# A change to a kernel

A Trainium2 kernel in raw Bass. Each change is traced through the code before it is run; then its result is given, and at the end why.

## The inputs

From the reference program:

~~~python
kernel_name = 'mk_vit_tower_cls_d1_tok_img1024_r4_167cc9'
~~~

The reference program's inputs, by name, type and shape:

~~~text
x: float32 [32, 3, 96, 96]
cls_tok: float32 [1, 1, 256]
L0_tok_W: float32 [768, 256]
L0_tok_b: float32 [256]
L0_tok_cls_token: float32 [1, 1, 256]
L0_tok_pos_emb: float32 [37, 256]
L0_attn_qkv_w: float32 [768, 256]
L0_attn_qkv_b: float32 [768]
L0_attn_o_w: float32 [256, 256]
L0_attn_o_b: float32 [256]
L0_attn_q_norm_w: float32 [16]
L0_attn_q_norm_b: float32 [16]
L0_attn_k_norm_w: float32 [16]
L0_attn_k_norm_b: float32 [16]
L0_ffn_w_gate: int32 [768, 256]
L0_ffn_w_up: int32 [768, 256]
L0_ffn_w_down: int32 [256, 768]
~~~

## The kernel

This version passes the check below. Parts that the changes do not touch are left out, as marked.

~~~python
from contextlib import ExitStack
import concourse.bass as bass
from concourse import mybir
from concourse.alu_op_type import AluOpType as ALU
ACT = mybir.ActivationFunctionType
F32 = mybir.dt.float32
F16 = mybir.dt.float16
I32 = mybir.dt.int32
AX = mybir.AxisListType
P = 128
BANK = 512
IMAGES, CH, SIDE, PATCH = 32, 3, 96, 16
GRID = SIDE // PATCH
EMB = 256
KE = EMB // P
TOK = GRID * GRID + 2
FEAT = CH * PATCH * PATCH
KF = FEAT // P
HALF = PATCH // 2
GI = 3
GT = GI * TOK
NG = -(-IMAGES // GI)
LAST_ROWS = (IMAGES - GI * (NG - 1)) * TOK
XIMG = 16
XROWS = XIMG * GRID
# ... lines 26 to 33 stand in the diff
NCH = NG // CG
LN_EPS = 1e-5
RSQRT_MAGIC = float(0x5F3759DF)
NEWTON_TURNS = 3
NEWTON_OPS = 3 * NEWTON_TURNS + 1
QUANT = 1.0 / 127.0
XSCALE = 2.0 ** 11
HSCALE = 2.0 ** -3
class Group:
    def __init__(self, i, c):
        self.n = 2 * i + c
        self.buf = c % 2
        self.turn = i + c // 2
        self.real = not isinstance(self.n, int) or 0 <= self.n < NG
def positive(n):
    return not isinstance(n, int) or n > 0
def vit_kernel(nc, x, cls_tok, w_emb, b_emb, cls_token, pos_emb, qkv_w, qkv_b, o_w, o_b,
               qn_w, qn_b, kn_w, kn_b, w_gate, w_up, w_down, out):
    with ExitStack() as ctx:
        def sb(name, shape, dt=F32):
            return ctx.enter_context(nc.sbuf_tensor(name, shape, dt))
        def sem(name):
            return ctx.enter_context(nc.semaphore(name))
        ident = sb("ident", [P, P])
        ident16 = sb("ident16", [P, P], F16)
        xrow = sb("xrow", [P, XTILES, CH, PATCH, GRID, PATCH])
        xcut = sb("xcut", [P, CH, 2, GRID, HALF * PATCH])
        xpt = sb("xpt", [P, KF, NG * GI, TOK])
        xs = sb("xs", [P, 2, KF, GT])
        wemb = sb("wemb", [P, CH, 2, EMB])
        wqkv_raw = sb("wqkv_raw", [P, QKV // P, EMB])
        wqkv = sb("wqkv", [P, KE, QKV])
        wo_raw = sb("wo_raw", [P, KE, EMB])
        wo = sb("wo", [P, KE, EMB])
        wmean = sb("wmean", [P, KE, 2 * HEADS])
        bqkv = sb("bqkv", [P, QKV])
        bmean = sb("bmean", [P, 2 * HEADS])
        bo = sb("bo", [P, EMB])
# ... lines 72 to 80 stand in the diff
        mv1 = sb("mv1", [P, 2, 2])
        ve1 = sb("ve1", [P, 2])
        rstd1 = sb("rstd1", [P, 2])
        xn1 = sb("xn1", [P, 2, EMB])
        x1t = sb("x1t", [P, 2, KE, GT])
        qk = sb("qk", [P, 2, 2 * EMB])
        sq = sb("sq", [P, 2 * EMB])
        ss = sb("ss", [P, 2, 2 * HEADS])
        ve_qk = sb("ve_qk", [P, 2 * HEADS])
        rstd_qk = sb("rstd_qk", [P, 2, 2 * HEADS])
        newton = sb("newton", [P, 2 * HEADS])
# ... lines 92 to 103 stand in the diff
        stats2 = sb("stats2", [P, 6])
        mv2 = sb("mv2", [P, 2])
        ve2 = sb("ve2", [P, 1])
        rstd2 = sb("rstd2", [P, 1])
        xn2 = sb("xn2", [P, EMB])
        x2hi = sb("x2hi", [P, KE, NG * GT], F16)
        x2lo = sb("x2lo", [P, KE, NG * GT], F16)
        wraw = xrow.rearrange("p t c a w b -> p t (c a w b)")[:, 0].bitcast(I32).rearrange("p (n e) -> p n e", n=3)
        w16 = sb("w16", [P, 3, MT * EMB], F16)
        wgt = sb("wgt", [P, KE, HID], F16)
        wut = sb("wut", [P, KE, HID], F16)
        wdt = sb("wdt", [P, MT, EMB], F16)
        sil = sb("sil", [P, 2, CG * GT])
# ... lines 117 to 125 stand in the diff
        rows_loaded, cols_loaded = sem("rows_loaded"), sem("cols_loaded")
        ident_zero, ident_ready, ident16_ready = sem("ident_zero"), sem("ident_ready"), sem("ident16_ready")
        rows_zeroed, xpt_zeroed, qm_zeroed = sem("rows_zeroed"), sem("xpt_zeroed"), sem("qm_zeroed")
        consts_ready, par_ready, tok_added, qkv_w_centred = sem("consts_ready"), sem("par_ready"), sem("tok_added"), sem("qkv_w_centred")
        means_done, bmeans_done, kln_ready = sem("means_done"), sem("bmeans_done"), sem("kln_ready")
        xcut_ready = sem("xcut_ready")
        xt_done, xt_evac_act, xt_evac_dve = sem("xt_done"), sem("xt_evac_act"), sem("xt_evac_dve")
        wt_done, wt_evac = sem("wt_done"), sem("wt_evac")
# ... lines 134 to 143 left out
        ve_qk_done, rstd_qk_done, qkn_done, qkt_evac = sem("ve_qk_done"), sem("rstd_qk_done"), sem("qkn_done"), sem("qkt_evac")
        max_done, sub_done, exp_done, sum_done = sem("max_done"), sem("sub_done"), sem("exp_done"), sem("sum_done")
        rsum_done, probs_ready, pt_evac, ot_evac = sem("rsum_done"), sem("probs_ready"), sem("pt_evac"), sem("ot_evac")
# ... lines 147 to 149 left out
        w16_ready, fwt_done, fwt_evac = sem("w16_ready"), sem("fwt_done"), sem("fwt_evac")
        gu_done, silu_done, hf_done = sem("gu_done"), sem("silu_done"), sem("hf_done")
        hhi_done, hlo_done, down_done = sem("hhi_done"), sem("hlo_done"), sem("down_done")
        y_ready, y_stored = sem("y_ready"), sem("y_stored")
# ... lines 154 to 172 stand in the diff
            x_dram = x.rearrange("b c (hp p1) w -> b hp c (p1 w)", p1=PATCH)
            xrow_flat = xrow.rearrange("p t c a w b -> p t c (a w b)")
            def load_x(t):
                for c in range(CH):
                    sp.dma_start(xrow_flat[0:XROWS, t, c], x_dram[t * XIMG:(t + 1) * XIMG, :, c]).then_inc(x_loaded[t], 16)
            load_x(0)
            sp.dma_start(wqkv_raw[:], qkv_w.rearrange("(t p) k -> p t k", p=P)).then_inc(wqkv_loaded, 16)
            sp.dma_start(wo_raw[:], o_w.rearrange("(t p) k -> p t k", p=P)).then_inc(wo_loaded, 16)
            w_dram = w_emb.rearrange("(h p c) e -> p h (c e)", h=2, p=P)
            for hh in range(2):
                sp.dma_start(wemb[:, :, hh, :], w_dram[:, hh].rearrange("p (c e) -> p c e", c=CH)).then_inc(wemb_loaded, 16)
            for n, v in enumerate((qn_w, qn_b, kn_w, kn_b)):
                sp.dma_start(lnp[:, n:n + 1], v.partition_broadcast(P // HD).rearrange("r (d a) -> r d a", a=1)).then_inc(cols_loaded, 16)
            load_x(1)
            sp.wait_ge(xcut_ready, KF)
            for n, w in enumerate((w_gate, w_up)):
                sp.dma_start(wraw[:, n].rearrange("p (t k) -> p t k", t=MT), w.rearrange("(t p) k -> p t k", p=P)).then_inc(ffn_loaded[n], 16)
            sp.dma_start(wraw[:, 2].rearrange("p (t k) -> p t k", t=KE), w_down.rearrange("(t p) k -> p t k", p=P)).then_inc(ffn_loaded[2], 16)
            def move_v(g):
# ... lines 192 to 194 left out
                sp.wait_ge(v_ready, count)
                sp.wait_ge(v2_free, count)
                for im in range(GI):
                    for hp in range(2):
# ... lines 199 to 205 stand in the diff
                sp.dma_start(out_rows[g * GT:g * GT + rows], h2[0:rows, g]).then_inc(y_stored, 16)
            sp.wait_ge(y_stored, 16 * NG)
        @block.gpsimd
        def _(pool):
            nc.gpsimd.memset(ident[:], 0.0).then_inc(ident_zero, 1)
            pool.wait_ge(ident_zero, 1)
            nc.gpsimd.affine_select(out=ident[:], in_=ident[:], compare_op=ALU.not_equal, fill=1.0, base=0,
                                    pattern=[[-1, P]], channel_multiplier=1).then_inc(ident_ready, 1)
            nc.gpsimd.memset(tok_pos[:], 0.0).then_inc(rows_zeroed, 1)
            nc.gpsimd.memset(xpt.rearrange("p k b t -> p k b t")[:, :, IMAGES:NG * GI, :], 0.0)
            nc.gpsimd.memset(xpt[:, :, 0:IMAGES, 0:2], 0.0).then_inc(xpt_zeroed, 1)
            nc.gpsimd.memset(mhalf[:], -0.5).then_inc(consts_ready, 1)
            nc.gpsimd.memset(qm[:], 0.0).then_inc(qm_zeroed, 1)
# ... lines 219 to 250 left out
            def norm_qk(g):
                if not g.real:
                    return
                pool.wait_ge(rstd_qk_done, g.n + 1)
                view = qk[0:GT, g.buf].rearrange("p (h d) -> p h d", d=HD)
                nc.gpsimd.tensor_tensor(view, view, rstd_qk[0:GT, g.buf].unsqueeze(2).to_broadcast([GT, 2 * HEADS, HD]),
                                        ALU.mult).then_inc(qkn_done, 1)
            def norm_probs(g):
# ... lines 259 to 261 left out
                view = prob[0:GT, g.buf].rearrange("p j h k -> p (j h) k")
                nc.gpsimd.tensor_tensor(view, view, rsum[0:GT, g.buf].unsqueeze(2).to_broadcast([GT, HEADS, TOK]),
                                        ALU.mult).then_inc(probs_ready, 1)
            pool.wait_ge(rows_loaded, 16 * (4 * GI + 2))
# ... lines 266 to 306 stand in the diff
            def embed(g):
                if not g.real:
# ... lines 309 to 315 stand in the diff
            def turn_xn1(g):
                if not g.real:
                    return
                pe.wait_ge(xn1_done, g.n + 1)
                for k in range(KE):
                    mm = pe.transpose(emb_ps[:, k * GT:(k + 1) * GT], xn1[0:GT, g.buf, k * P:(k + 1) * P], ident[0:GT, 0:GT])
                mm.then_inc(x1t_done, 1)
            def project_qkv(g):
# ... lines 324 to 326 left out
                if positive(g.n - 2):
                    pe.wait_ge(pt_evac, 2 * (g.n - 2))
                for k in range(KE):
                    pe.matmul(ptq_ps0[0:GT], x1t[:, g.buf, k], wqkv[:, k, 0:2 * EMB], start=(k == 0), stop=(k == KE - 1))
                for k in range(KE):
                    mm = pe.matmul(ptq_ps1[0:GT, 0:EMB], x1t[:, g.buf, k], wqkv[:, k, 2 * EMB:QKV], start=(k == 0), stop=(k == KE - 1))
                mm.then_inc(qkv_done, 1)
            def turn_qk(g):
# ... lines 335 to 337 left out
                if g.real and (not isinstance(g.n, int) or g.n + 1 < NG):
                    pe.wait_ge(x1t_evac, g.n + 2)
                for k in range(2 * KE):
                    mm = pe.transpose(emb_ps[:, k * GT:(k + 1) * GT], qk[0:GT, g.buf, k * P:(k + 1) * P], ident[0:GT, 0:GT])
                mm.then_inc(qkt_done, 1)
# ... lines 343 to 356 stand in the diff
                mm.then_inc(scores_done, 1)
            def turn_probs(g):
                if not g.real:
                    return
                pe.wait_ge(probs_ready, g.n + 1)
# ... lines 362 to 372 stand in the diff
                    return
                pe.wait_ge(pt_evac, 2 * (g.n + 1))
                pe.wait_ge(v_moved[g.buf], 16 * 2 * GI * (g.turn + 1))
                if positive(g.n):
# ... lines 377 to 386 stand in the diff
                    return
                pe.wait_ge(ot_evac, g.n + 1)
                for k in range(KE):
                    mm = pe.matmul(out_ps[0:GT, 0:EMB], ot[:, k], wo[:, k], start=(k == 0), stop=(k == KE - 1))
                mm.then_inc(o_done, 1)
            def turn_xn2(g):
# ... lines 393 to 395 left out
                for k in range(KE):
                    mm = pe.transpose(out_ps[:, k * GT:(k + 1) * GT], xn2[0:GT, k * P:(k + 1) * P], ident[0:GT, 0:GT])
                mm.then_inc(x2t_done, 1)
            def slot(i, s):
                embed(Group(i, s + 2))
                turn_probs(Group(i, s - 1))
                turn_xn2(Group(i, s - 2))
                scores(Group(i, s))
                turn_xn1(Group(i, s + 2))
                attend(Group(i, s - 1))
# ... lines 406 to 426 stand in the diff
            acc = (ptq_ps0, ptq_ps1, out_ps)
            def gate_up(c, m, groups):
                T = groups * GT
# ... lines 430 to 440 stand in the diff
            def down(c, m, groups):
                pe.wait_ge(hhi_done, c * MT + m + 1)
                pe.wait_ge(hlo_done, c * MT + m + 1)
                if m == 0 and positive(c):
                    pe.wait_ge(y_ready, c * CG)
                for q in range(groups):
                    for part in (hhi, hlo):
                        mm = pe.matmul(acc[q][0:GT, 0:EMB], part[:, m % 2, q * GT:(q + 1) * GT], wdt[:, m],
                                       start=(m == 0 and part is hhi), stop=(m == MT - 1 and part is hlo))
                mm.then_inc(down_done, 1)
            def chunk(c, groups):
                for m in range(MT):
# ... lines 453 to 455 left out
                down(c, MT - 1, groups)
            chunk(0, CG)
            with pe.Fori(1, NCH) as c:
                chunk(c, CG)
# ... lines 460 to 485 stand in the diff
            def load_xs(g):
                if not g.real:
                    return
                if positive(g.n - 1):
                    act.wait_ge(emb_done, g.n - 1)
                act.dma_start(xs[:, g.buf], xpt.rearrange("p k b t -> p k (b t)")[:, :, bass.ds(g.n * GT, GT)]).then_inc(xs_loaded[g.buf], 16)
            def evac_pt(g):
                if not g.real:
                    return
                if positive(g.n):
# ... lines 496 to 502 stand in the diff
                act.wait_ge(sub_done, g.n + 1)
                view = prob[0:GT, g.buf].rearrange("p j h k -> p (j h k)")
                nc.scalar.activation(view, view, ACT.Exp, scale=float(HD) ** -0.5).then_inc(exp_done, 1)
            def evac_ot(g):
# ... lines 507 to 511 left out
                nc.scalar.copy(ot[:], out_ps[:, 0:KE * GT].rearrange("p (k t) -> p k t", k=KE)).then_inc(ot_evac, 1)
            def evac_x1t(g):
# ... lines 514 to 516 left out
                nc.scalar.copy(x1t[:, g.buf], emb_ps[:, 0:KE * GT].rearrange("p (k t) -> p k t", k=KE)).then_inc(x1t_evac, 1)
            def evac_qkt(g):
                if not g.real:
# ... lines 520 to 532 stand in the diff
                if not g.real:
                    return
                act.wait_ge(qk_ready, g.n + 1)
                if positive(g.n):
                    act.wait_ge(ss_done, g.n)
                nc.scalar.activation(sq[0:GT], qk[0:GT, g.buf], ACT.Square).then_inc(sq_done, 1)
            def high_x2(g):
# ... lines 540 to 542 left out
                nc.scalar.copy(x2hi[:, :, bass.ds(g.n * GT, GT)], out_ps[:, 0:KE * GT].rearrange("p (k t) -> p k t", k=KE)).then_inc(x2hi_done, 1)
            def slot(i, s):
                evac_pt(Group(i, s - 1))
                high_x2(Group(i, s - 2))
                evac_x1t(Group(i, s + 2))
                exponentials(Group(i, s))
                evac_ot(Group(i, s - 1))
# ... lines 550 to 572 stand in the diff
                    n = c * MT + m
                    act.wait_ge(gu_done, n + 1)
                    if positive(n - 1):
                        act.wait_ge(hf_done, n - 1)
                    nc.scalar.activation(sil[:, m % 2, 0:T], score_ps[:, m % 2, 0:T], ACT.Silu, scale=QUANT / XSCALE).then_inc(silu_done, 1)
# ... lines 578 to 580 left out
                    nc.scalar.copy(hhi[:, m % 2, 0:T], hf[:, m % 2, 0:T]).then_inc(hhi_done, 1)
            chunk(0, CG)
            with act.Fori(1, NCH) as c:
                chunk(c, CG)
            chunk(NCH, NG - NCH * CG)
        @block.vector
# ... lines 587 to 622 stand in the diff
            nc.vector.tensor_tensor(tok_add[0:GT], tok_add[0:GT], tok_pos[0:GT], ALU.add).then_inc(tok_added, 1)
            dve.wait_ge(bmeans_done, 1)
            nc.vector.tensor_scalar(bmean[0:GT], bmean[0:GT], 1.0 / HD, None, ALU.mult).then_inc(bmeans_done, 1)
# ... lines 626 to 650 stand in the diff
                    return
                dve.wait_ge(emb_done, g.n + 1)
                if positive(g.n - 1):
                    dve.wait_ge(res_ready, g.n - 1)
                nc.vector.tensor_tensor(h_emb[0:GT, g.buf], emb_ps[0:GT, 0:EMB], tok_add[0:GT], ALU.add).then_inc(h_ready, 1)
                dve.wait_ge(h_ready, g.n + 1)
                nc.vector.bn_stats(stats1[0:GT, g.buf], h_emb[0:GT, g.buf]).then_inc(stats1_done, 1)
            def token_variance(g):
                if not g.real:
                    return
                nc.vector.bn_aggr(mv1[0:GT, g.buf], stats1[0:GT, g.buf]).then_inc(mv1_done, 1)
                dve.wait_ge(mv1_done, g.n + 1)
                nc.vector.tensor_scalar(ve1[0:GT, g.buf:g.buf + 1], mv1[0:GT, g.buf, 1:2], LN_EPS, None, ALU.add).then_inc(ve1_done, 1)
            def sum_probs(g):
                if not g.real:
# ... lines 666 to 674 stand in the diff
                    return
                dve.wait_ge(rstd1_done, g.n + 1)
                if positive(g.n - 1):
                    dve.wait_ge(x1t_done, g.n - 1)
                nc.vector.tensor_scalar(xn1[0:GT, g.buf], h_emb[0:GT, g.buf], mv1[0:GT, g.buf, 0:1], rstd1[0:GT, g.buf:g.buf + 1],
                                        ALU.subtract, ALU.mult).then_inc(xn1_done, 1)
# ... lines 681 to 696 left out
            def norm_residual(g):
# ... lines 698 to 700 left out
                nc.vector.tensor_scalar(xn2[0:GT], hcur[0:GT], mv2[0:GT, 0:1], rstd2[0:GT], ALU.subtract, ALU.mult).then_inc(xn2_done, 1)
            def bias_qkv(g):
# ... lines 703 to 706 left out
                    dve.wait_ge(qkt_done, g.n - 1)
                nc.vector.tensor_tensor(qk[0:GT, g.buf], ptq_ps0[0:GT], bqkv[0:GT, 0:2 * EMB], ALU.add).then_inc(qk_ready, 1)
                if positive(g.turn):
# ... lines 710 to 720 stand in the diff
                if not g.real:
                    return
                y, half, v = rstd_qk[0:GT, g.buf], newton[0:GT], ve_qk[0:GT]
                base = g.n * NEWTON_OPS
                dve.wait_ge(ve_qk_done, g.n + 1)
                if positive(g.n - 1):
                    dve.wait_ge(qkn_done, g.n - 1)
                nc.vector.tensor_scalar(half.bitcast(I32), v.bitcast(I32), 1, None, ALU.arith_shift_right).then_inc(newton_done, 1)
                dve.wait_ge(newton_done, base + 1)
                nc.vector.tensor_scalar(y.bitcast(I32), half.bitcast(I32), -1.0, RSQRT_MAGIC, ALU.mult, ALU.add).then_inc(newton_done, 1)
                for t in range(NEWTON_TURNS):
                    dve.wait_ge(newton_done, base + 3 * t + 2)
                    nc.vector.scalar_tensor_tensor(out=half, in0=y, scalar=-0.5, in1=y, op0=ALU.mult, op1=ALU.mult).then_inc(newton_done, 1)
                    dve.wait_ge(newton_done, base + 3 * t + 3)
                    nc.vector.tensor_tensor(half, half, v, ALU.mult).then_inc(newton_done, 1)
                    dve.wait_ge(newton_done, base + 3 * t + 4)
                    nc.vector.scalar_tensor_tensor(out=y, in0=half, scalar=1.5, in1=y, op0=ALU.add, op1=ALU.mult)\
                        .then_inc(newton_done if t < NEWTON_TURNS - 1 else rstd_qk_done, 1)
            def low_x2(g):
# ... lines 740 to 742 left out
                nc.vector.tensor_tensor(x2lo[:, :, bass.ds(g.n * GT, GT)], out_ps[:, 0:KE * GT].rearrange("p (k t) -> p k t", k=KE),
                                        x2hi[:, :, bass.ds(g.n * GT, GT)], ALU.subtract).then_inc(x2lo_done, 1)
            def slot(i, s):
                embedded, attended = Group(i, s + 2), Group(i, s - 1)
                embed_tokens(embedded)
                if embedded.real:
# ... lines 749 to 769 stand in the diff
                T = groups * GT
                for m in range(MT):
                    n = c * MT + m
# ... lines 773 to 779 stand in the diff
                dve.wait_ge(down_done, (c + 1) * MT)
                for q in range(groups):
                    row = h2[0:GT, c * CG + q]
                    nc.vector.scalar_tensor_tensor(out=row, in0=acc[q][0:GT, 0:EMB], scalar=QUANT / HSCALE,
                                                   in1=row, op0=ALU.mult, op1=ALU.add).then_inc(y_ready, 1)
            chunk(0, CG)
            with dve.Fori(1, NCH) as c:
                chunk(c, CG)
            chunk(NCH, NG - NCH * CG)
# ... lines 789 to 805 left out
~~~

## The check

Each version is built for the chip and then run in the instruction-level simulator with its race detector on. The run must end, and the outputs must be finite and agree with the reference within bounds. A version can fail by a data race, a semaphore race, a deadlock, NaN or inf, wrong values, a read of memory that it has not written, or a refusal by the build. The simulator fills memory that was never written with NaN and refuses most reads of bytes that still belong to an earlier tile. The race detector takes semaphore waits and drains, with what follows from them, as order. Queue order serves between TensorE's matmuls and transposes, except in the row-tile case below; on another engine it does not order a compute instruction's write after an earlier compute instruction's read, whatever the distance. It also counts as data races, when nothing orders them, two engines on one PSUM bank and 32-partition quadrant, reads included; two matmuls from different row tiles of one tiling mode into one bank and quadrant; and two Pool instructions in which different Q7 cores both read or both write the same 16 partitions, the cores being counted from each operand's start partition. A wait on an engine's compute instruction covers its earlier compute instructions. Most reads of SBUF or PSUM bytes last written under another tensor's name are refused, padding included.

## Change 1, to the kernel above

~~~diff
--- before.py
+++ after.py
@@ -26,8 +26,10 @@
 XTILES = IMAGES // XIMG
 HEADS, HD = 16, 16
 QKV = 3 * EMB
-HG = 4
+HG = 2
+HR = P // HG // HD
 PAIR = 2 * TOK
+NPAIR = HEADS // 2
 HID = 768
 MT = HID // P
 CG = 3
@@ -72,9 +74,9 @@
         tok_pos = sb("tok_pos", [P, EMB])
         tok_add = sb("tok_add", [P, EMB])
         lnp = sb("lnp", [P, 4])
-        par = sb("par", [P, 2])
-        klnw = sb("klnw", [P, 2])
-        klnb = sb("klnb", [P, 2])
+        par = sb("par", [P, HR])
+        klnw = sb("klnw", [P, HR])
+        klnb = sb("klnb", [P, HR])
         mhalf = sb("mhalf", [P, 1])
         h_emb = sb("h_emb", [P, 2, EMB])
         stats1 = sb("stats1", [P, 2, 6])
@@ -92,12 +94,12 @@
         vt = sb("vt", [P, 2, 2, HD, HEADS // 2])
         v2 = sb("v2", [PAIR, 2, GI, 2 * HD, HEADS // 2])
         qm = sb("qm", [P, KE, GI * (GT + TOK)])
-        k2 = sb("k2", [P, KE, 2, GT])
-        prob = sb("prob", [P, 2, HG, 2 * 2, TOK])
+        k2 = sb("k2", [P, KE, HR, GT])
+        prob = sb("prob", [P, 2, HG, KE * HR, TOK])
         smax = sb("smax", [P, 2, HEADS])
         ssum = sb("ssum", [P, 2, HEADS])
         rsum = sb("rsum", [P, 2, HEADS])
-        pt = sb("pt", [PAIR, HG * 2, GT])
+        pt = sb("pt", [PAIR, NPAIR, GT])
         ot = sb("ot", [P, KE, GT])
         h2 = sb("h2", [P, NG, EMB])
         hcur = sb("hcur", [P, EMB])
@@ -117,9 +119,12 @@
         hf = sb("hf", [P, 2, CG * GT])
         hhi = sb("hhi", [P, 2, CG * GT], F16)
         hlo = sb("hlo", [P, 2, CG * GT], F16)
-        ps = [ctx.enter_context(nc.psum_tensor(f"ps{b}", [P, BANK], F32)) for b in range(4, 8)]
+        def bank(name):
+            return ctx.enter_context(nc.psum_tensor(name, [P, BANK], F32))
         score_ps = ctx.enter_context(nc.psum_tensor("score_ps", [P, HG, BANK], F32))
-        ptq_ps0, ptq_ps1, out_ps, emb_ps = ps
+        spare_ps = ctx.enter_context(nc.psum_tensor("spare_ps", [P, 2, BANK], F32))
+        ptq_ps0, ptq_ps1, out_ps, emb_ps = bank("ptq_ps0"), bank("ptq_ps1"), bank("out_ps"), bank("emb_ps")
+        x_banks = [score_ps[:, 0], score_ps[:, 1], spare_ps[:, 0], spare_ps[:, 1]]
         x_loaded = [sem(f"x_loaded{t}") for t in range(XTILES)]
         wemb_loaded, wqkv_loaded, wo_loaded = sem("wemb_loaded"), sem("wqkv_loaded"), sem("wo_loaded")
         ffn_loaded = [sem(f"ffn_loaded{i}") for i in range(3)]
@@ -154,19 +159,29 @@
         out_rows = out.rearrange("b t e -> (b t) e")
         FW_SETS = MT * KE
         FW_BATCH = 4
+        QKT_EVACS = 1 + HR
         XT_WP = 3
         XT_BATCHES = KF * (GRID // XT_WP)
         W_BATCHES = (QKV // P) * KE // 4 + KE * KE // 4
         AHEAD, BEHIND = 2, 2
         steady = (NG - AHEAD - BEHIND) // 2
-        def slots(eng, run_slot):
+        def x_bank(n):
+            return x_banks[n % 4] if n < XT_BATCHES else x_banks[2 + n % 2]
+        def slots(eng, run_slot, before_slot):
             for s in range(-AHEAD, BEHIND):
+                before_slot.get(s, lambda: None)()
                 run_slot(0, s)
             with eng.Fori(0, steady) as i:
                 run_slot(i, BEHIND)
                 run_slot(i, BEHIND + 1)
             for s in range(BEHIND + 2 * steady, NG + BEHIND):
                 run_slot(0, s)
+        def x_turned(n):
+            return x_bank(n)[:, 0:XT_WP * XROWS].rearrange("p (wp b hp) -> p wp b hp", wp=XT_WP, b=XIMG)
+        def x_patches(n):
+            t, f, w0 = n // XT_BATCHES, n % XT_BATCHES // (GRID // XT_WP), n % (GRID // XT_WP) * XT_WP
+            tokens = xpt[:, f, t * XIMG:(t + 1) * XIMG, 2:TOK]
+            return tokens.rearrange("p b (hp wp) -> p wp b hp", wp=GRID)[:, w0:w0 + XT_WP]
         block = ctx.enter_context(nc.Block())
         @block.sync
         def _(sp):
@@ -199,7 +214,7 @@
                         sp.dma_start(v2[hp * TOK:(hp + 1) * TOK, g.buf, im, hp * HD:(hp + 1) * HD], vt[im * TOK:(im + 1) * TOK, g.buf, hp]).then_inc(v_moved[g.buf], 16)
             def slot(i, s):
                 move_v(Group(i, s + 1))
-            slots(sp, slot)
+            slots(sp, slot, {})
             for g in range(NG):
                 sp.wait_ge(y_ready, g + 1)
                 rows = GT if g < NG - 1 else LAST_ROWS
@@ -266,41 +281,44 @@
             def slot(i, s):
                 rstd_of_tokens(Group(i, s + 2))
                 residual(Group(i, s + 2))
+                norm_qk(Group(i, s + 1))
                 norm_probs(Group(i, s))
                 rstd_of_residual(Group(i, s - 1))
-                norm_qk(Group(i, s + 2))
                 keep_residual(Group(i, s - 1))
-            slots(pool, slot)
+            def cast_ffn_weights():
+                for w in range(3):
+                    pool.wait_ge(ffn_loaded[w], 16)
+                    nc.gpsimd.tensor_copy(w16[:, w], wraw[:, w]).then_inc(w16_ready, 1)
+            slots(pool, slot, {1: cast_ffn_weights})
         @block.tensor
         def _(pe):
             pe.wait_ge(ident_ready, 1)
-            n = 0
-            for t in range(XTILES):
+            def turn_x(t):
+                n = t * XT_BATCHES
                 for f in range(KF):
                     pe.wait_ge(xcut_ready, t * KF + f + 1)
                     for w0 in range(0, GRID, XT_WP):
-                        bank = score_ps[:, n % HG]
-                        if n >= HG:
-                            pe.wait_ge(xt_evac_act if n % 2 == 0 else xt_evac_dve, (n - HG) // 2 + 1)
+                        used = n - 4 if t == 0 else n - 2
+                        if used >= 0:
+                            pe.wait_ge(xt_evac_dve if used % 2 else xt_evac_act, used // 2 + 1)
                         for w in range(XT_WP):
-                            src = xcut[0:XROWS, f // 2, f % 2, w0 + w]
-                            mm = pe.transpose(bank[:, w * XROWS:(w + 1) * XROWS], src, ident[0:XROWS, 0:XROWS])
+                            mm = pe.transpose(x_bank(n)[:, w * XROWS:(w + 1) * XROWS], xcut[0:XROWS, f // 2, f % 2, w0 + w],
+                                              ident[0:XROWS, 0:XROWS])
                         mm.then_inc(xt_done, 1)
                         n += 1
-                if t == 0:
-                    pe.wait_ge(wqkv_loaded, 16)
-                    pe.wait_ge(wo_loaded, 16)
-                    m = 0
-                    for raw, tiles in ((wqkv_raw, QKV // P), (wo_raw, KE)):
-                        for k in range(KE):
-                            for r0 in range(0, tiles, 3 if tiles > KE else 2):
-                                step = 3 if tiles > KE else 2
-                                if m >= 2:
-                                    pe.wait_ge(wt_evac, m - 1)
-                                for r in range(step):
-                                    mm = pe.transpose(ps[m % 2][:, r * P:(r + 1) * P], raw[:, r0 + r, k * P:(k + 1) * P], ident[:])
-                                mm.then_inc(wt_done, 1)
-                                m += 1
+            turn_x(0)
+            pe.wait_ge(wqkv_loaded, 16)
+            pe.wait_ge(wo_loaded, 16)
+            m = 0
+            for raw, tiles, step in ((wqkv_raw, QKV // P, 3), (wo_raw, KE, KE)):
+                for k in range(KE):
+                    for r0 in range(0, tiles, step):
+                        if m >= 2:
+                            pe.wait_ge(wt_evac, m - 1)
+                        for r in range(step):
+                            mm = pe.transpose((ptq_ps0, ptq_ps1)[m % 2][:, r * P:(r + 1) * P], raw[:, r0 + r, k * P:(k + 1) * P], ident[:])
+                        mm.then_inc(wt_done, 1)
+                        m += 1
             pe.wait_ge(wemb_loaded, 32)
             pe.wait_ge(qkv_w_centred, 3)
             pe.wait_ge(wt_evac, 6)
@@ -309,7 +327,7 @@
                     return
                 pe.wait_ge(xs_loaded[g.buf], 16 * (g.turn + 1))
                 if positive(g.n - 1):
-                    pe.wait_ge(qkt_evac, 3 * (g.n - 1))
+                    pe.wait_ge(qkt_evac, QKT_EVACS * (g.n - 1))
                 for f in range(KF):
                     mm = pe.matmul(emb_ps[0:GT, 0:EMB], xs[:, g.buf, f], wemb[:, f // 2, f % 2], start=(f == 0), stop=(f == KF - 1))
                 mm.then_inc(emb_done, 1)
@@ -343,14 +361,14 @@
             def scores(g):
                 if not g.real:
                     return
-                pe.wait_ge(qkt_evac, 3 * (g.n + 1))
+                pe.wait_ge(qkt_evac, QKT_EVACS * (g.n + 1))
                 if positive(g.n):
                     pe.wait_ge(sub_done, g.n)
                 for a in range(KE):
                     for im in range(GI):
                         for j in range(HG):
-                            rows = slice(j * 32, (j + 1) * 32)
-                            mm = pe.matmul(score_ps[0:GT, j, a * PAIR:(a + 1) * PAIR],
+                            rows = slice(j * (P // HG), (j + 1) * (P // HG))
+                            mm = pe.matmul(score_ps[0:GT, j, a * HR * TOK:(a + 1) * HR * TOK],
                                            qm[rows, a, im * GT:(im + 1) * GT],
                                            k2[rows, a, :, im * TOK:(im + 1) * TOK],
                                            start=(im == 0), stop=(im == GI - 1))
@@ -362,11 +380,10 @@
                 if not isinstance(g.n, int) or g.n + 2 < NG:
                     pe.wait_ge(qk_ready, g.n + 3)
                     pe.wait_ge(v_ready, g.n + 3)
-                for c in range(2 * HG):
-                    bank = ptq_ps0 if c < HG else ptq_ps1
+                for c in range(NPAIR):
                     src = prob[0:GT, g.buf].rearrange("p j h k -> p (j h k)")[:, c * PAIR:(c + 1) * PAIR]
-                    mm = pe.transpose(bank[0:PAIR, (c % HG) * GT:(c % HG + 1) * GT], src, ident[0:GT, 0:GT])
-                    if c % HG == HG - 1:
+                    mm = pe.transpose((ptq_ps0, ptq_ps1)[c // 4][0:PAIR, (c % 4) * GT:(c % 4 + 1) * GT], src, ident[0:GT, 0:GT])
+                    if c % 4 == 3:
                         mm.then_inc(pt_done, 1)
             def attend(g):
                 if not g.real:
@@ -377,10 +394,11 @@
                     pe.wait_ge(x2lo_done, g.n)
                 for a in range(KE):
                     for im in range(GI):
-                        for j in range(HG):
-                            mm = pe.matmul(out_ps[j * 32:(j + 1) * 32, a * GT + im * TOK:a * GT + (im + 1) * TOK],
-                                           v2[:, g.buf, im, :, a * HG + j],
-                                           pt[:, 2 * j + a, im * TOK:(im + 1) * TOK], start=True, stop=True)
+                        for c in range(NPAIR // KE):
+                            at = (c // 2) * (2 * KE) + a * 2 + c % 2
+                            mm = pe.matmul(out_ps[c * 32:(c + 1) * 32, a * GT + im * TOK:a * GT + (im + 1) * TOK],
+                                           v2[:, g.buf, im, :, a * (NPAIR // KE) + c],
+                                           pt[:, at, im * TOK:(im + 1) * TOK], start=True, stop=True)
                 mm.then_inc(v2_free, 1)
             def project_out(g):
                 if not g.real:
@@ -406,21 +424,22 @@
                 turn_qk(Group(i, s + 1))
                 project_qkv(Group(i, s + 2))
                 project_out(Group(i, s - 1))
-            slots(pe, slot)
-            pe.wait_ge(ident16_ready, 1)
-            pe.wait_ge(w16_ready, 3)
-            for b in range(3 * FW_SETS // FW_BATCH):
-                if b == 0:
-                    pe.wait_ge(sub_done, NG)
-                if b >= 2:
-                    pe.wait_ge(fwt_evac, b - 1)
-                bank = score_ps[:, b % 2].bitcast(F16)
-                for q in range(FW_BATCH):
-                    n = b * FW_BATCH + q
-                    w, n = n // FW_SETS, n % FW_SETS
-                    src = w16[:, w, n * P:(n + 1) * P]
-                    mm = pe.transpose(bank[:, q * P:(q + 1) * P], src, ident16[:])
-                mm.then_inc(fwt_done, 1)
+            def turn_ffn_weights():
+                pe.wait_ge(ident16_ready, 1)
+                pe.wait_ge(w16_ready, 3)
+                for b in range(3 * FW_SETS // FW_BATCH):
+                    if b == 0:
+                        pe.wait_ge(xt_evac_act, XTILES * XT_BATCHES // 2)
+                        pe.wait_ge(xt_evac_dve, XTILES * XT_BATCHES // 2)
+                    if b >= 2:
+                        pe.wait_ge(fwt_evac, b - 1)
+                    for q in range(FW_BATCH):
+                        w, n = divmod(b * FW_BATCH + q, FW_SETS)
+                        src = w16[:, w, n * P:(n + 1) * P]
+                        mm = pe.transpose(spare_ps[:, b % 2].bitcast(F16)[:, q * P:(q + 1) * P], src, ident16[:])
+                    mm.then_inc(fwt_done, 1)
+            slots(pe, slot, {0: lambda: turn_x(1), 1: turn_ffn_weights})
+            pe.wait_ge(sub_done, NG)
             pe.wait_ge(fwt_evac, 3 * FW_SETS // FW_BATCH)
             pe.wait_ge(x2lo_done, NG)
             pe.wait_ge(pt_evac, 2 * NG)
@@ -430,11 +449,11 @@
                 n = c * MT + m
                 if positive(n - 1):
                     pe.wait_ge(hf_done, n - 1)
-                for b, w in ((m % 2, wgt), (2 + m % 2, wut)):
+                for gate_or_up, w in ((score_ps, wgt), (spare_ps, wut)):
                     step = 0
                     for k in range(KE):
                         for part in (x2hi, x2lo):
-                            mm = pe.matmul(score_ps[:, b, 0:T], w[:, k, m * P:(m + 1) * P], part[:, k, bass.ds(c * (CG * GT), T)],
+                            mm = pe.matmul(gate_or_up[:, m % 2, 0:T], w[:, k, m * P:(m + 1) * P], part[:, k, bass.ds(c * (CG * GT), T)],
                                            start=(step == 0), stop=(step == 2 * KE - 1))
                             step += 1
                 mm.then_inc(gu_done, 1)
@@ -460,26 +479,19 @@
             chunk(NCH, NG - NCH * CG)
         @block.scalar
         def _(act):
-            n = 0
-            for t in range(XTILES):
-                for f in range(KF):
-                    for w0 in range(0, GRID, XT_WP):
-                        if n % 2 == 0:
-                            act.wait_ge(xt_done, n + 1)
-                            nc.scalar.copy(
-                                xpt[:, f, t * XIMG:(t + 1) * XIMG, 2:TOK].rearrange("p b (hp wp) -> p wp b hp", wp=GRID)[:, w0:w0 + XT_WP],
-                                score_ps[:, n % HG, 0:XT_WP * XROWS].rearrange("p (wp b hp) -> p wp b hp", wp=XT_WP, b=XIMG),
-                            ).then_inc(xt_evac_act, 1)
-                        n += 1
-                if t == 0:
-                    for m in range(4):
-                        act.wait_ge(wt_done, m + 1)
-                        nc.scalar.copy(wqkv[:, m // 2, (m % 2) * 3 * P:(m % 2 + 1) * 3 * P], ps[m % 2][:, 0:3 * P]).then_inc(wt_evac, 1)
-                    for m in range(4, 6):
-                        act.wait_ge(wt_done, m + 1)
-                        nc.scalar.copy(wo[:, m - 4], ps[m % 2][:, 0:EMB]).then_inc(wt_evac, 1)
-            act.wait_ge(xt_evac_act, XTILES * XT_BATCHES // 2)
-            act.wait_ge(xt_evac_dve, XTILES * XT_BATCHES // 2)
+            def evac_x(t):
+                for n in range(t * XT_BATCHES, (t + 1) * XT_BATCHES, 2):
+                    act.wait_ge(xt_done, n + 1)
+                    nc.scalar.copy(x_patches(n), x_turned(n)).then_inc(xt_evac_act, 1)
+            evac_x(0)
+            for m in range(4):
+                act.wait_ge(wt_done, m + 1)
+                nc.scalar.copy(wqkv[:, m // 2, (m % 2) * 3 * P:(m % 2 + 1) * 3 * P], (ptq_ps0, ptq_ps1)[m % 2][:, 0:3 * P]).then_inc(wt_evac, 1)
+            for m in range(4, 6):
+                act.wait_ge(wt_done, m + 1)
+                nc.scalar.copy(wo[:, m - 4], (ptq_ps0, ptq_ps1)[m % 2][:, 0:EMB]).then_inc(wt_evac, 1)
+            act.wait_ge(xt_evac_act, XT_BATCHES // 2)
+            act.wait_ge(xt_evac_dve, XT_BATCHES // 2)
             act.wait_ge(xpt_zeroed, 1)
             act.wait_ge(kln_ready, 1)
             act.wait_ge(qm_zeroed, 1)
@@ -496,7 +508,7 @@
                     act.wait_ge(v2_free, g.n + 2)
                 for b in range(2):
                     act.wait_ge(pt_done, 2 * g.n + b + 1)
-                    nc.scalar.copy(pt[:, b * HG:(b + 1) * HG], (ptq_ps0, ptq_ps1)[b][0:PAIR, 0:HG * GT].rearrange("p (c t) -> p c t", c=HG)).then_inc(pt_evac, 1)
+                    nc.scalar.copy(pt[:, b * 4:(b + 1) * 4], (ptq_ps0, ptq_ps1)[b][0:PAIR, 0:4 * GT].rearrange("p (c t) -> p c t", c=4)).then_inc(pt_evac, 1)
             def exponentials(g):
                 if not g.real:
                     return
@@ -520,13 +532,11 @@
                     return
                 act.wait_ge(qkt_done, g.n + 1)
                 for a in range(KE):
-                    nc.scalar.activation(qm[:, a].rearrange("p (i c) -> p i c", i=GI)[:, :, 0:TOK],
-                                         emb_ps[:, a * GT:(a + 1) * GT].rearrange("p (i t) -> p i t", i=GI),
-                                         ACT.Identity, bias=lnp[:, 1:2], scale=lnp[:, 0:1]).then_inc(qkt_evac, 1) if a == KE - 1 else \
-                        nc.scalar.activation(qm[:, a].rearrange("p (i c) -> p i c", i=GI)[:, :, 0:TOK],
-                                             emb_ps[:, a * GT:(a + 1) * GT].rearrange("p (i t) -> p i t", i=GI),
-                                             ACT.Identity, bias=lnp[:, 1:2], scale=lnp[:, 0:1])
-                for p in range(2):
+                    cp = nc.scalar.activation(qm[:, a].rearrange("p (i c) -> p i c", i=GI)[:, :, 0:TOK],
+                                              emb_ps[:, a * GT:(a + 1) * GT].rearrange("p (i t) -> p i t", i=GI),
+                                              ACT.Identity, bias=lnp[:, 1:2], scale=lnp[:, 0:1])
+                cp.then_inc(qkt_evac, 1)
+                for p in range(HR):
                     nc.scalar.activation(k2[:, :, p], emb_ps[:, KE * GT:2 * KE * GT].rearrange("p (a t) -> p a t", a=KE),
                                          ACT.Identity, bias=klnb[:, p:p + 1], scale=klnw[:, p:p + 1]).then_inc(qkt_evac, 1)
             def squares(g):
@@ -550,23 +560,25 @@
                 evac_qkt(Group(i, s + 1))
                 load_xs(Group(i, s + 3))
                 squares(Group(i, s + 2))
+            def evac_later_x():
+                evac_x(1)
+                act.wait_ge(xt_evac_act, XTILES * XT_BATCHES // 2)
+                act.wait_ge(xt_evac_dve, XTILES * XT_BATCHES // 2)
+            def evac_ffn_weights():
+                for b in range(3 * FW_SETS // FW_BATCH):
+                    act.wait_ge(fwt_done, b + 1)
+                    w, n = divmod(b * FW_BATCH, FW_SETS)
+                    src = spare_ps[:, b % 2].bitcast(F16)[:, 0:FW_BATCH * P]
+                    if w < 2:
+                        dst = (wgt, wut)[w].rearrange("p k (m c) -> p m k c", c=P)[:, n // KE:(n + FW_BATCH) // KE]
+                        nc.scalar.copy(dst, src.rearrange("p (m k c) -> p m k c", k=KE, c=P)).then_inc(fwt_evac, 1)
+                    else:
+                        for q in range(FW_BATCH):
+                            k, m = divmod(n + q, MT)
+                            cp = nc.scalar.copy(wdt[:, m, k * P:(k + 1) * P], src[:, q * P:(q + 1) * P])
+                        cp.then_inc(fwt_evac, 1)
             load_xs(Group(0, 0))
-            slots(act, slot)
-            for b in range(3 * FW_SETS // FW_BATCH):
-                act.wait_ge(fwt_done, b + 1)
-                w, n = divmod(b * FW_BATCH, FW_SETS)
-                src = score_ps[:, b % 2].bitcast(F16)[:, 0:FW_BATCH * P]
-                if w < 2:
-                    m = n // KE
-                    dst = (wgt, wut)[w].rearrange("p k (m c) -> p m k c", c=P)[:, m:m + FW_BATCH // KE]
-                    src = src.rearrange("p (m k c) -> p m k c", k=KE, c=P)
-                else:
-                    for q in range(FW_BATCH):
-                        k, m = divmod(n + q, MT)
-                        cp = nc.scalar.copy(wdt[:, m, k * P:(k + 1) * P], src[:, q * P:(q + 1) * P])
-                    cp.then_inc(fwt_evac, 1)
-                    continue
-                nc.scalar.copy(dst, src).then_inc(fwt_evac, 1)
+            slots(act, slot, {0: evac_later_x, 1: evac_ffn_weights})
             def chunk(c, groups):
                 T = groups * GT
                 for m in range(MT):
@@ -587,36 +599,29 @@
         def _(dve):
             dve.wait_ge(ident_ready, 1)
             nc.vector.tensor_copy(ident16[:], ident[:]).then_inc(ident16_ready, 1)
-            for p in range(2):
-                cols = ident.rearrange("p (j q d) -> p j q d", q=2, d=HD)[:, :, p]
+            for p in range(HR):
+                cols = ident.rearrange("p (j q d) -> p j q d", q=HR, d=HD)[:, :, p]
                 nc.vector.tensor_reduce(par[:, p:p + 1], cols, AX.XY, ALU.add).then_inc(par_ready, 1)
-            n = 0
-            for t in range(XTILES):
+            def cut_and_evac_x(t):
                 dve.wait_ge(x_loaded[t], 16 * CH)
                 for f in range(KF):
                     if t > 0:
                         dve.wait_ge(xt_done, XT_BATCHES * (t - 1) + 2 * (f + 1))
                     nc.vector.tensor_copy(xcut[0:XROWS, f // 2, f % 2].rearrange("p w (a b) -> p a w b", b=PATCH),
                                           xrow[0:XROWS, t, f // 2, (f % 2) * HALF:(f % 2 + 1) * HALF]).then_inc(xcut_ready, 1)
-                for f in range(KF):
-                    for w0 in range(0, GRID, XT_WP):
-                        if n % 2 == 1:
-                            dve.wait_ge(xt_done, n + 1)
-                            nc.vector.tensor_copy(
-                                xpt[:, f, t * XIMG:(t + 1) * XIMG, 2:TOK].rearrange("p b (hp wp) -> p wp b hp", wp=GRID)[:, w0:w0 + XT_WP],
-                                score_ps[:, n % HG, 0:XT_WP * XROWS].rearrange("p (wp b hp) -> p wp b hp", wp=XT_WP, b=XIMG),
-                            ).then_inc(xt_evac_dve, 1)
-                        n += 1
-                if t == 0:
-                    dve.wait_ge(wt_evac, 4)
-                    for k in range(KE):
-                        nc.vector.tensor_reduce(wmean[:, k], wqkv[:, k, 0:2 * EMB].rearrange("p (h d) -> p h d", d=HD), AX.X, ALU.add).then_inc(means_done, 1)
-                    for k in range(KE):
-                        view = wqkv[:, k, 0:2 * EMB].rearrange("p (h d) -> p h d", d=HD)
-                        dve.wait_ge(means_done, KE + k if k else KE)
-                        nc.vector.tensor_scalar(wmean[:, k], wmean[:, k], 1.0 / HD, None, ALU.mult).then_inc(means_done, 1)
-                        dve.wait_ge(means_done, KE + k + 1)
-                        nc.vector.tensor_tensor(view, view, wmean[:, k].unsqueeze(2).to_broadcast([P, 2 * HEADS, HD]), ALU.subtract).then_inc(qkv_w_centred, 1)
+                for n in range(t * XT_BATCHES + 1, (t + 1) * XT_BATCHES, 2):
+                    dve.wait_ge(xt_done, n + 1)
+                    nc.vector.tensor_copy(x_patches(n), x_turned(n)).then_inc(xt_evac_dve, 1)
+            cut_and_evac_x(0)
+            dve.wait_ge(wt_evac, 4)
+            for k in range(KE):
+                nc.vector.tensor_reduce(wmean[:, k], wqkv[:, k, 0:2 * EMB].rearrange("p (h d) -> p h d", d=HD), AX.X, ALU.add).then_inc(means_done, 1)
+            for k in range(KE):
+                view = wqkv[:, k, 0:2 * EMB].rearrange("p (h d) -> p h d", d=HD)
+                dve.wait_ge(means_done, KE + k)
+                nc.vector.tensor_scalar(wmean[:, k], wmean[:, k], 1.0 / HD, None, ALU.mult).then_inc(means_done, 1)
+                dve.wait_ge(means_done, KE + k + 1)
+                nc.vector.tensor_tensor(view, view, wmean[:, k].unsqueeze(2).to_broadcast([P, 2 * HEADS, HD]), ALU.subtract).then_inc(qkv_w_centred, 1)
             dve.wait_ge(rows_loaded, 16 * (4 * GI + 2))
             bview = bqkv[0:GT, 0:2 * EMB].rearrange("p (h d) -> p h d", d=HD)
             nc.vector.tensor_reduce(bmean[0:GT], bview, AX.X, ALU.add).then_inc(bmeans_done, 1)
@@ -626,25 +631,22 @@
             dve.wait_ge(bmeans_done, 2)
             nc.vector.tensor_tensor(bview, bview, bmean[0:GT].unsqueeze(2).to_broadcast([GT, 2 * HEADS, HD]), ALU.subtract).then_inc(qkv_w_centred, 1)
             dve.wait_ge(cols_loaded, 16 * 4)
-            dve.wait_ge(par_ready, 2)
+            dve.wait_ge(par_ready, HR)
             nc.vector.tensor_scalar(klnw[:], par[:], lnp[:, 2:3], None, ALU.mult)
             nc.vector.tensor_scalar(klnb[:], par[:], lnp[:, 3:4], None, ALU.mult).then_inc(kln_ready, 1)
-            for w in range(3):
-                dve.wait_ge(ffn_loaded[w], 16)
-                nc.vector.tensor_copy(w16[:, w], wraw[:, w]).then_inc(w16_ready, 1)
             dve.wait_ge(tok_added, 1)
             dve.wait_ge(qkv_w_centred, 3)
             def shift_scores(g):
                 if not g.real:
                     return
-                view = score_ps[0:GT, :, 0:KE * PAIR].rearrange("p j (h k) -> p j h k", k=TOK)
+                view = score_ps[0:GT, :, 0:KE * HR * TOK].rearrange("p j (h k) -> p j h k", k=TOK)
                 dve.wait_ge(scores_done, g.n + 1)
                 nc.vector.tensor_reduce(smax[0:GT, g.buf].rearrange("p (j h) -> p j h", j=HG), view, AX.X, ALU.max).then_inc(max_done, 1)
                 dve.wait_ge(max_done, g.n + 1)
                 if positive(g.n - 1):
                     dve.wait_ge(pt_done, 2 * (g.n - 1))
                 nc.vector.tensor_tensor(prob[0:GT, g.buf], view,
-                                        smax[0:GT, g.buf].rearrange("p (j h) -> p j h", j=HG).unsqueeze(3).to_broadcast([GT, HG, 4, TOK]),
+                                        smax[0:GT, g.buf].rearrange("p (j h) -> p j h", j=HG).unsqueeze(3).to_broadcast([GT, HG, KE * HR, TOK]),
                                         ALU.subtract).then_inc(sub_done, 1)
             def embed_tokens(g):
                 if not g.real:
@@ -666,9 +668,7 @@
                     return
                 dve.wait_ge(exp_done, g.n + 1)
                 nc.vector.tensor_reduce(ssum[0:GT, g.buf], prob[0:GT, g.buf].rearrange("p j h k -> p (j h) k"), AX.X, ALU.add).then_inc(sum_done, 1)
-            def invert_sums(g):
-                if not g.real:
-                    return
+                dve.wait_ge(sum_done, g.n + 1)
                 nc.vector.reciprocal(rsum[0:GT, g.buf], ssum[0:GT, g.buf]).then_inc(rsum_done, 1)
             def norm_tokens(g):
                 if not g.real:
@@ -710,11 +710,14 @@
                     dve.wait_ge(v_moved[g.buf], 16 * 2 * GI * g.turn)
                 nc.vector.tensor_tensor(vt[0:GT, g.buf].rearrange("p q d c -> p q c d"), ptq_ps1[0:GT, 0:EMB].rearrange("p (c q d) -> p q c d", q=2, d=HD),
                                         bqkv[0:GT, 2 * EMB:QKV].rearrange("p (c q d) -> p q c d", q=2, d=HD), ALU.add).then_inc(v_ready, 1)
-            def variance_qk(g):
+            def sum_squares(g):
                 if not g.real:
                     return
                 dve.wait_ge(sq_done, g.n + 1)
                 nc.vector.tensor_reduce(ss[0:GT, g.buf], sq[0:GT].rearrange("p (h d) -> p h d", d=HD), AX.X, ALU.add).then_inc(ss_done, 1)
+            def variance_qk(g):
+                if not g.real:
+                    return
                 dve.wait_ge(ss_done, g.n + 1)
                 nc.vector.tensor_scalar(ve_qk[0:GT], ss[0:GT, g.buf], 1.0 / HD, LN_EPS, ALU.mult, ALU.add).then_inc(ve_qk_done, 1)
             def rstd_heads(g):
@@ -749,21 +752,19 @@
                     dve.wait_ge(stats1_done, embedded.n + 1)
                 low_x2(Group(i, s - 2))
                 token_variance(embedded)
+                rstd_heads(Group(i, s + 1))
                 norm_tokens(embedded)
                 shift_scores(Group(i, s))
                 sum_probs(Group(i, s))
                 bias_qkv(embedded)
-                variance_qk(embedded)
                 add_attention(attended)
                 if attended.real:
                     dve.wait_ge(stats2_done, attended.n + 1)
-                if Group(i, s).real:
-                    dve.wait_ge(sum_done, Group(i, s).n + 1)
-                invert_sums(Group(i, s))
+                sum_squares(embedded)
                 residual_variance(attended)
-                rstd_heads(embedded)
+                variance_qk(embedded)
                 norm_residual(attended)
-            slots(dve, slot)
+            slots(dve, slot, {0: lambda: cut_and_evac_x(1)})
             dve.wait_ge(h2_kept, NG)
             acc = (ptq_ps0, ptq_ps1, out_ps)
             def chunk(c, groups):
@@ -773,7 +774,7 @@
                     dve.wait_ge(silu_done, n + 1)
                     if positive(n - 1):
                         dve.wait_ge(hhi_done, n - 1)
-                    nc.vector.scalar_tensor_tensor(out=hf[:, m % 2, 0:T], in0=score_ps[:, 2 + m % 2, 0:T], scalar=QUANT / XSCALE * HSCALE,
+                    nc.vector.scalar_tensor_tensor(out=hf[:, m % 2, 0:T], in0=spare_ps[:, m % 2, 0:T], scalar=QUANT / XSCALE * HSCALE,
                                                    in1=sil[:, m % 2, 0:T], op0=ALU.mult, op1=ALU.mult).then_inc(hf_done, 1)
                     dve.wait_ge(hhi_done, n + 1)
                     nc.vector.tensor_tensor(hlo[:, m % 2, 0:T], hf[:, m % 2, 0:T], hhi[:, m % 2, 0:T], ALU.subtract).then_inc(hlo_done, 1)
~~~

### Trace

1. The diff in order.
- Constants: HG 4→2, HR = 128//2//16 = 4, NPAIR = 8. `par`, `klnw`, `klnb` and `k2` widen; `prob` becomes [P,2,2,8,38], `pt` [76,8,114].
- PSUM: `score_ps` 2 banks, `spare_ps` 2 banks, four single banks, `x_banks`.
- Helpers: `QKT_EVACS` = 5, `x_bank`, `slots` with `before_slot`, `x_turned`, `x_patches`.
- SP: passes `{}`.
- Pool: `norm_qk` moves to group s+1; it takes the `w16` casts before slot 1.
- PE: `turn_x(1)` before slot 0, FFN weight turns before slot 1 in `spare_ps`, 64-row score tiles, new pair index in `attend`, up-projection in `spare_ps`.
- Act: `evac_x(1)` before slot 0, FFN evacuation before slot 1, five `qkt_evac` increments for K/Q.
- DVE: second x tile before slot 0, `w16` casts removed, `rstd_heads` at s+1 early in the slot, `sum_squares` split off, reciprocal merged into `sum_probs`, `hf` reads `spare_ps`.

2. Space. PSUM: 2+2+4 = 8 banks, exactly all. SBUF bytes per partition, cumulative: idents 768; `xrow` 37632; `xcut` 56064; `xpt` 86160; `xs` 91632; `wemb` and both qkv weights 110064; `wo` pair 114160; `wmean` to `bo` 118640; token rows 120688; small columns 120756; `h_emb` and statistics 122884; `xn1`, `x1t` 126756; `qk`, `sq` 132900; norms 133668; `vt`, `v2` 141860; `qm`, `k2` 149156; `prob` and sums 154404; `pt`, `ot` 158964; `h2`, `hcur` 171252; second statistics and `xn2` 172316; `x2hi`/`x2lo` 182348; `w16` 191564; FFN weights 200780; `sil`, `hf` 206252; `hhi`, `hlo` 208988. The Trainium skill's SBUF page gives 224−16 = about 208 KiB usable, leaving about 3,800 bytes. About sixty tensors padded by at most 31 bytes add under 1860. It fits.

3. Do the x banks get reused too early? XT_BATCHES = 12. In tile 0, n=4 has `used` = 0 and waits `xt_evac_act` 1, the same bank. At n=12 the bank is `x_banks[2]`, last used by n=10; `used` = 10 waits act 6, which is batch 10. n=13 waits dve 6, batch 11. n=14 waits act 7, batch 12; n=23 waits dve 11, batch 21. All match. Batches 8 and 9 were last in `score_ps`; Act waits `xt_evac_act` and `xt_evac_dve` at 6 before any `evac_qkt`, and `scores(0)` waits `qkt_evac` 5. Closed.

4. Is `xpt` complete when loaded? Group g holds images 3g to 3g+2. Groups 0, 1, 2 (images 0 to 8) load before slot 0, all in tile 0 (images 0 to 15). Group 3 loads in slot 0, after `evac_later_x` waits 12 and 12. Tile 1 writes images 16 to 31, other bytes than the loads in flight. The two leading tokens are covered by `xpt_zeroed`.

5. Does the insertion before slot 0 hang? DVE waits `x_loaded[1]` 48, then for f=0 `xt_done` 2, f=5 `xt_done` 12, all met by tile 0; these waits also free `xcut`. It cuts all six, raising `xcut_ready` to 12, before evacuating. PE turns 12 and 13, Act takes even, DVE odd. Slot −1 needs nothing from slot 0: `turn_qk(0)` hangs on `norm_qk(0)` and `rstd_heads(0)`, both in slot −1, and the latter on `variance_qk(0)` of slot −2. No cycle.

6. FFN weights before slot 1. SP overwrites `xrow` tile 0 after `xcut_ready` 6, so its reader is finished. Pool waits each `ffn_loaded` at 16 and casts SBUF int32 to fp16 SBUF, no PSUM operand. The bytes of `wraw` are 3·1536 words = 4608, all 128 partitions, written under `xrow`. PE waits `w16_ready` 3 and both x counts at 12, then batch b≥2 waits `fwt_evac` b−1. Nine batches: b=0 has w=0, n=0; b=3 w=1, n=0; b=8 w=2, n=8. Act evacuates in the same gap, adding one per batch, to 9. Pool reaches the cast after slot 0, whose last real need, `norm_probs(0)`, is served by DVE slot 0. No engine needs slot 1 for that.

7. Scores. Rows are 0:64 and 64:128, j=0 in bank 0, j=1 in bank 1, so the two row tiles never share a bank. Output columns are a·152 to a·152+152, ending at 304 < 512. The start for a=1 clears bits in the bank, yet group a=0 has already stopped in that bank, and bits, not data, are cleared (PSUM page of the Trainium skill). `k2[rows, a, :, 38 columns]` gives 4·38 = 152. `par` from q=4 marks partitions with (p//16)%4 = q, so the mask picks head a·8+j·4+q. Each `par` column is made by one reduction, `par_ready` 4, and `kln_ready` precedes use. The query blocks read at im·114 land on offsets 0, 38, 76 of the window, from writes at im·152.

8. Does `attend` find the right heads? Flat probability index is j·8+a·4+q, so pair index is 4j+2a+q//2. With c = 2j+q//2, `at` = (c//2)·4+2a+c%2. c=0,a=0: 0, heads 0,1. c=1,a=1: 3, heads 10,11, index 1·4+2 → pair 3. c=3,a=1: 4+2+1 = 7, heads 14,15. `v2` index a·4+c is 0, 5, 7, matching. Outputs stay in quadrants 32c. `turn_probs` marks c=3 and 7, so `pt_done` is 2 per group.

9. Count check. `evac_qkt` raises once after both Q halves and four times for K: 5. `embed(n)` waits 5(n−1), meaning groups through n−2 evacuated; last trip n=10 waits 45. `scores(10)` waits 55. `turn_qk(s+1)` follows `scores(s)` in PE order, and Act waits `qkt_done` before rewriting the single `qm` and `k2`.

10. Newton scratch is one buffer. Could `rstd_heads(n)` overwrite `newton` while the last operation for n−1 still reads it? `qkn_done` n−1 covers only group n−2. Between the two calls stands `bias_qkv(n)`, in the slot of `rstd_heads(n−1)` and after it. It takes PE's `project_qkv(n)`, queued after `turn_qk(n−1)`, which reads `qk` as normalised by Pool's `norm_qk(n−1)`, which waits `rstd_qk_done` n. The head waits of `turn_qk` and `bias_qkv` are in omitted lines, untouched, but both consume those results. Trips: n=1 uses `bias_qkv(1)` in slot −1; n=5 uses slot 3; n=10 uses `bias_qkv(10)` in slot 8. Closed by that chain.

11. `ve_qk` is also single. `variance_qk(s+2)` writes it at the end of slot s after `rstd_heads(s+1)`. Newton increments total 2+3+3+2 = 10, and the wait for base+10 precedes the final operation, so every `ve_qk` read is already waited for. `sq` is freed by `ss_done`, and `rstd_heads` waits `ve_qk_done`.

12. Slot cycle? DVE in slot s waits in `sum_squares(s+2)` for Act, which first does `evac_qkt(s+1)`, needing PE `turn_qk(s+1)`, needing Pool `norm_qk(s+1)`. Pool now does that before `norm_probs(s)`, and DVE gives `rstd_heads(s+1)` early. PE needs none of DVE's tail in this slot. Pool's `rstd_of_residual` waits after `norm_qk`, so it blocks nothing needed.

13. Merged sums: `sum_done` is waited before the reciprocal. `rsum[buf]` of n−2 is freed because `shift_scores(n)` waits `pt_done` 2(n−1), behind `probs_ready`. The reduce view [114,2,8,38] matches the broadcast and `smax` as 2·8.

14. FFN stage: PE waits `sub_done` 11 for `score_ps` and `fwt_evac` 9 for `spare_ps`. Gate and up use bank m%2; `hf_done` n−1 frees both, as `hf` waits `silu_done`. Width 342 fits a bank.

15. No fault was found. The riskiest new access is the write of `newton` by the earlier `rstd_heads`; it is closed by `bias_qkv(embedded)` through `project_qkv` behind `turn_qk`. The residual doubt lies in omitted wait lines. The forecast is a pass.

Verdict before the run: it passes the check (chance of passing: 84 in 100).

### Result

The version passed the check.

## Why change 1 passed

A near version read memory that it had not written, or went out of bounds:

~~~text
RuntimeError: Attempt to read data for sbuf tensor pt (id: 49) accessed memory that's uninitialized
~~~

From that version to this one:

~~~diff
--- before.py
+++ after.py
@@ -509,5 +509,5 @@
                 for b in range(2):
                     act.wait_ge(pt_done, 2 * g.n + b + 1)
-                    nc.scalar.copy(pt[:, b * HG:(b + 1) * HG], (ptq_ps0, ptq_ps1)[b][0:PAIR, 0:HG * GT].rearrange("p (c t) -> p c t", c=HG)).then_inc(pt_evac, 1)
+                    nc.scalar.copy(pt[:, b * 4:(b + 1) * 4], (ptq_ps0, ptq_ps1)[b][0:PAIR, 0:4 * GT].rearrange("p (c t) -> p c t", c=4)).then_inc(pt_evac, 1)
             def exponentials(g):
                 if not g.real:
~~~

The new tiling separates two meanings that `HG = 4` used to share: the number of score row tiles and the number of pair transposes held in one PSUM bank. With `HG = 2` there are still eight pairs. `turn_probs` puts four in each bank at `(c % 4) * GT`, and `attend` reads `pt` slots 0 to 7 through `at = (c // 2) * (2 * KE) + a * 2 + c % 2`. The copy `pt[:, b * 4:(b + 1) * 4]` from `0:4 * GT` writes slots 0 to 3 and then 4 to 7, so every slot is written before `attend` passes its wait on `pt_evac`.

The near version kept `HG` in that copy. It wrote `pt[:, 0:2]` and `pt[:, 2:4]`, taking transposes 0, 1, 4 and 5, and still raised `pt_evac` twice per group. The waits were therefore met while slots 4 to 7 had never been written. The message names `pt` as uninitialized. The first such read is likely the matmul with a=0, im=0, c=2, where `at` is 4; the message names no instruction. The deciding rule comes from the stated check: a version can fail by a read of memory that it has not written. Slots 2 and 3 would also have held the wrong pairs (not run alone).

On a chip. No chip run of this version is shown, and a pass in the simulator leaves that open.

The trace in hindsight. The pass was forecast, but the access that the near version broke was never traced. Step 1 leaves the `pt` copy out of its Act line. Step 8 tests which slot holds which heads and that `pt_done` rises twice, yet never asks which instruction writes slots 4 to 7. Recounted, the byte total 208988, the x-bank waits, the five `qkt_evac` increments and the ten Newton increments hold. Step 10 rests on left-out head waits of `turn_qk` and `bias_qkv`; the clean run settles that doubt for the simulator's race detector. The slot-cycle argument of step 12 is settled likewise.

To carry over. When a tiling constant changes value, check each remaining use for a second meaning it carried, and count the slots that the copy writes against every index its reader uses; a completion count that stays right does not show that all slots were filled.
